# A change to a kernel

A Trainium2 kernel in raw Bass. Each change is traced through the code before it is run; then its result is given, and at the end why.

## The inputs

The reference program's inputs, by name, type and shape:

~~~text
L0_attn_x: float32 [4, 1024, 256]
L0_attn_W_Q: float32 [512, 256]
L0_attn_W_K: float32 [512, 256]
L0_attn_W_V: float32 [512, 256]
L0_attn_W_g_w: float32 [512, 256]
L0_attn_W_g_b: float32 [512]
L0_attn_W_O: float32 [256, 512]
L0_attn_decay_log: float32 [8]
L0_ffn_gate_w: float32 [8, 256]
L0_ffn_gate_up_proj: float32 [8, 2048, 256]
L0_ffn_down_proj: float32 [8, 256, 1024]
L1_attn_Wq: float32 [256, 256]
L1_attn_bq: float32 [256]
L1_attn_Wk: float32 [256, 256]
L1_attn_bk: float32 [256]
L1_attn_Wv: float32 [256, 256]
L1_attn_bv: float32 [256]
L1_ffn_w_gate: float32 [704, 256]
L1_ffn_w_up: float32 [704, 256]
L1_ffn_w_down: float32 [256, 704]
~~~

## The kernel

This version passes the check below. Parts that the changes do not touch are left out, as marked.

~~~python
from contextlib import ExitStack
import concourse.bass as bass
from concourse import mybir
F32 = mybir.dt.float32
F32R = mybir.dt.float32r
U32 = mybir.dt.uint32
I32 = mybir.dt.int32
ALU = mybir.AluOpType
ACT = mybir.ActivationFunctionType
AX = mybir.AxisListType
P = 128
B, SEQ, DM = 4, 1024, 256
# ... lines 13 to 18 stand in the diff
HV = DK + 1
NE, FI = 8, 1024
BLK = 256
NSUB = (2 * B * SEQ + NE * (P - 1)) // P
NS = NE + (NSUB - NE) % 2
NBLK = (NSUB - NS) // 2
NSLOT = NBLK + NS
STR = B * SEQ + BLK
# ... lines 27 to 41 left out
        self.sem, self.base, self.n = sem, 0, 0
    def begin(self, base):
        self.base, self.n = base, 0
    def one(self):
        self.n += 1
        return 1
# ... lines 48 to 72 left out
def build_constants(nc, g):
    with ExitStack() as ctx:
        def sem(name):
            return ctx.enter_context(nc.semaphore(name))
        def sb(name, shape, dt=F32):
            return ctx.enter_context(nc.sbuf_tensor(name, shape, dt))
        loaded, decay_in, filled, masked = sem("loaded"), sem("decay_in"), sem("filled"), sem("masked")
        clamped, lng_ready, table = sem("clamped"), sem("lng_ready"), sem("table")
        zeroed, w_hi_done, w_lo_done = sem("zeroed"), sem("w_hi_done"), sem("w_lo_done")
# ... lines 82 to 86 left out
        after = sb("after", [P, P])
# ... lines 88 to 92 left out
        with nc.Block() as block:
# ... lines 94 to 100 left out
            def _(pool):
# ... lines 102 to 105 left out
                nc.gpsimd.iota(after[:, :], [[1, P]], base=1, channel_multiplier=0,
                               allow_small_or_imprecise_dtypes=True).then_inc(filled, 1)
                nc.gpsimd.iota(left[:, :], [[0, 1]], base=P - 1, channel_multiplier=-1,
                               allow_small_or_imprecise_dtypes=True).then_inc(filled, 1)
                nc.gpsimd.iota(g.iota8[:, :], [[1, NE]], base=0, channel_multiplier=0,
                               allow_small_or_imprecise_dtypes=True).then_inc(filled, 1)
                nc.gpsimd.iota(g.region[:, :], [[STR, NE]], base=0, channel_multiplier=0,
                               allow_small_or_imprecise_dtypes=True).then_inc(filled, 1)
                nc.gpsimd.iota(g.blk_no[:, 0:NBLK], [[1, NBLK]], base=0, channel_multiplier=0,
                               allow_small_or_imprecise_dtypes=True).then_inc(filled, 1)
                nc.gpsimd.iota(g.blk_no[:, NBLK:NSLOT], [[1, NS]], base=0, channel_multiplier=0,
# ... lines 117 to 127 stand in the diff
                nc.gpsimd.affine_select(out=g.tri[:, :], in_=g.tri[:, :], compare_op=ALU.is_gt,
                                        fill=0.0, base=0, pattern=[[1, P]],
                                        channel_multiplier=-1).then_inc(masked, 1)
                pool.wait_ge(table, 1)
                nc.gpsimd.affine_select(out=g.decay_mask[:, :, :], in_=g.decay_mask[:, :, :],
                                        compare_op=ALU.is_ge, fill=0.0, base=0,
                                        pattern=[[0, NH], [1, P]],
                                        channel_multiplier=-1).then_inc(masked, 1)
                pool.wait_ge(masked, 3)
            @block.vector
            def _(dve):
                nc.vector.memset(g.ones[:, :], 1.0)
                nc.vector.memset(g.zero_rows[:, :], 0.0)
                nc.vector.memset(g.state[:, :, :], 0.0)
                nc.vector.memset(g.vaug[:, :, :], 1.0)
                nc.vector.memset(g.count[:, :], 0.0)
                nc.vector.memset(g.neg_half[:, :], -0.5)
# ... lines 145 to 151 stand in the diff
                    nc.vector.memset(g.diag[0:DK, 2 * HV * k:2 * HV * k + HV], 1.0)
# ... lines 153 to 164 left out
            def _(act):
# ... lines 166 to 180 left out
                for k, (hi, lo) in enumerate(g.w_cut):
                    nc.scalar.copy(hi[:, :, :], whole[k][:, :, :]).then_inc(w_hi_done, 1)
                act.wait_ge(table, 2)
class BlockPlan:
    def __init__(self, nc, sem, sb):
        self.nc = nc
        self.step, self.rows_known, self.zeroed = sem("plan_step"), sem("rows_known"), sem("rows_zeroed")
        self.needed = sb("needed", [P, NE, NT])
        self.parts = sb("parts", [P, 2, NE])
# ... lines 190 to 196 stand in the diff
        self.past = sb("past", [P, NSLOT, NE])
        self.mine = sb("mine", [P, NSLOT, NE])
        self.owner = sb("owner", [P, NSLOT])
        self.used = sb("used", [P, NSLOT])
        self.row = sb("row", [P, NSLOT])
    def on_vector(self, dve, g):
        nc = self.nc
        parts, edge, held, single = self.parts, self.edge, self.held, self.single
        placed, one_shift, tail = self.placed, self.one_shift, self.tail
        past, mine, owner, used, row = self.past, self.mine, self.owner, self.used, self.row
        n = 0
        def issued(op):
            nonlocal n
            n += 1
            op.then_inc(self.step, 1)
        def chained(op):
            issued(op)
            dve.wait_ge(self.step, n)
        def over(a, blocks):
            return a.unsqueeze(1).to_broadcast([P, blocks, NE])
# ... lines 217 to 235 left out
        issued(nc.vector.scalar_tensor_tensor(out=single[:, :, :], in0=held[:, :, :], scalar=-2.0,
                                              in1=edge[:, :, 1, :], op0=ALU.mult, op1=ALU.add))
        chained(nc.vector.tensor_tensor(placed[:, :], held[:, 1, :], held[:, 0, :], ALU.subtract))
        issued(nc.vector.tensor_tensor(past[:, NBLK:NSLOT, :], number(NBLK, NSLOT), over(single[:, 1, :], NS),
# ... lines 240 to 258 stand in the diff
        nc.vector.tensor_copy(g.blk_weight[:, :], owner[:, :])
# ... lines 260 to 274 stand in the diff
            return ctx.enter_context(nc.semaphore(name))
        def sb(name, shape, dt=F32):
            return ctx.enter_context(nc.sbuf_tensor(name, shape, dt))
# ... lines 278 to 289 left out
        yT = sb("yT", [P, B, HD])
# ... lines 291 to 296 stand in the diff
        vare = sb("vare", [P, B])
# ... lines 298 to 306 left out
        chosen = sb("chosen", [P, 2 * B])
        pick = sb("pick", [P, 2 * B, NE])
        load = sb("load", [P, B, NE])
        base = sb("base", [P, B + 1, NE])
        rank = sb("rank", [P, B, NE])
        at = sb("at", [P, 2 * B, NE])
        slot = sb("slot", [P, 2 * B])
        slot_u = sb("slot_u", [P, 2 * B], U32)
# ... lines 315 to 328 left out
        qdec_done, state_step = sem("qdec_done"), sem("state_step")
# ... lines 330 to 335 stand in the diff
            if c == 0:
# ... lines 337 to 358 left out
        def rounds(one):
            for c in range(NC + 1):
                one(c, c % 2, c == 0, c == NC)
        def rows_of(c):
            return g.rows[:, (c - 1) * B:c * B, :]
        def more(c):
            return c < NC - 1
        with nc.Block() as block:
# ... lines 367 to 551 left out
            def _(act):
# ... lines 553 to 571 left out
                def output(c):
                    for b in range(B):
                        k = b % 2
                        act.wait_ge(tr_full[k], tr_use(c, 1 + b // 2) + 1)
                        nc.scalar.copy(yT[:, b, :], tr[k][:, :]).then_inc(tr_free[k], 1)
                def turn_x1(c):
                    for k in range(2):
                        act.wait_ge(tr_full[k], tr_use(c, 3) + 1)
                        nc.scalar.copy(x1T[:, 2 * k:2 * k + 2, :, :],
                                       tr[k][:, :].rearrange("p (b d t) -> p b d t", b=2, d=KD)).then_inc(tr_free[k], 1)
# ... lines 582 to 587 stand in the diff
                    if c >= 2:
                        act.wait_ge(tanh_done, c * B - B)
                    nc.scalar.copy(x_cut[s][0][:, :, :], xT[:, :, :]).then_inc(xT_hi_done, 1)
                def one(c, s, first, last):
# ... lines 592 to 604 left out
                    if not first:
# ... lines 606 to 611 stand in the diff
            def _(dve):
                steps, route = Steps(dve_step), Steps(route_step)
                def project(c, first):
                    for u in range(2 * NM):
                        k, j = u % 2, u // 2
                        dve.wait_ge(pj_free[k], pj_use(c, k, j) + 1)
                        if not first and u == 0:
                            for odd in range(2):
                                dve.wait_ge(sc_full[odd], c * B)
# ... lines 621 to 700 left out
                def choose(c, part):
# ... lines 702 to 729 left out
                    elif part == 2:
# ... lines 731 to 737 left out
                        nc.vector.tensor_tensor(pick[:, :, :],
                                                g.iota8[:, :].unsqueeze(1).to_broadcast([P, 2 * B, NE]),
# ... lines 740 to 746 stand in the diff
                        nc.vector.tensor_tensor(load[:, :, :], both[:, :, 0, :], both[:, :, 1, :],
                                                ALU.add).then_inc(load_done, 1)
                def place(c):
                    dve.wait_ge(pj_full[1], ranks_use(c) + 1)
                    here = pj[1][:, 0:B * NE].rearrange("p (b e) -> p b e", e=NE)
                    nc.vector.tensor_copy(base[:, 0, :], g.count[:, :]).then_inc(route_step, route.one())
# ... lines 753 to 766 left out
                    nc.vector.tensor_tensor(at[:, :, :].rearrange("p (b k) e -> p b k e", k=2),
                                            pick[:, :, :].rearrange("p (b k) e -> p b k e", k=2),
                                            rank[:, :, :].unsqueeze(2).to_broadcast([P, B, 2, NE]),
                                            ALU.mult).then_inc(route_step, route.one())
                    dve.wait_ge(route_step, route.value())
# ... lines 772 to 778 stand in the diff
# ... lines 779 to 830 left out
            def _(pool):
# ... lines 832 to 840 left out
                def spread(c):
                    pool.wait_ge(var_ready, c)
                    nc.gpsimd.tensor_tensor(rstd[:, :], vare[:, :], g.neg_half[:, 0:B],
                                            ALU.pow).then_inc(rstd_done, 1)
                def carry(c, b):
# ... lines 846 to 852 left out
                    for half in range(2):
                        pool.wait_ge(st_free, c * 2 * B + 2 * b + half + 1)
                        part = g.state[:, b, 4 * HV * half:4 * HV * (half + 1)]
# ... lines 856 to 867 stand in the diff
                    pool.wait_ge(xT_hi_done, c + 1)
                    nc.gpsimd.tensor_tensor(x_cut[s][1][:, :, :], xT[:, :, :], x_cut[s][0][:, :, :].bitcast(F32),
                                            ALU.subtract).then_inc(xT_lo_done, 1)
                def one(c, s, first, last):
                    if not last:
                        decay_q(c, first)
                    if not first:
                        spread(c)
                    if not last:
                        carry(c, 0)
                    if c > 1:
                        send(c - 1)
                    if not last:
                        carry(c, 1)
                        if more(c):
                            rest_x(c + 1, 1 - s)
                        carry(c, 2)
                        carry(c, 3)
                    if last:
                        send(c)
# ... lines 888 to 890 left out
def stage_experts(nc, g):
    with ExitStack() as ctx:
        def sem(name):
            return ctx.enter_context(nc.semaphore(name))
        def sb(name, shape, dt=F32):
            return ctx.enter_context(nc.sbuf_tensor(name, shape, dt))
        def banks(name):
            return [ctx.enter_context(nc.psum_tensor(f"{name}{k}", [P, 512], F32)) for k in range(2)]
        NMF = FI // P
        PIECE = KD * 2 * P
        TB = BLK // P
        G = 512 // BLK
        NG = NMF // G
        up_raw, down_raw = sb("up_raw", [P, NMF * PIECE]), sb("down_raw", [P, NMF * DM])
        with ExitStack() as halves:
# ... lines 906 to 909 left out
            x_hi, h_hi = half("x_hi", [P, KD, BLK]), half("h_hi", [P, NMF, BLK])
# ... lines 911 to 917 stand in the diff
        y_out = sb("y_out", [P, TB, DM])
# ... lines 919 to 925 stand in the diff
# ... lines 926 to 931 left out
# ... lines 932 to 938 stand in the diff
        xT1 = [x_single[:, s, :, :] for s in range(2)]
        h1 = [h_single[:, s, :, :] for s in range(2)]
        xs1_in, stored1 = [xs_in, sem("xs1_in")], [stored, sem("y1_stored")]
# ... lines 942 to 948 stand in the diff
            one(0, True, first=True)
            with eng.Fori(1, NBLK - 1) as i:
                one(i, True)
            one(NBLK - 1, False)
        with nc.Block() as block:
            @block.sync
            def _(sp):
# ... lines 956 to 961 stand in the diff
                    half = NMF * PIECE // 2
                    for k in range(2):
                        if not first:
                            sp.wait_ge(up_lo_done, i * NG - NG + (k + 1) * NG // 2)
                        sp.dma_start(up_raw[:, k * half:(k + 1) * half],
                                     g.gupT[bass.ds(weight, P), k * half:(k + 1) * half]).then_inc(up_in[k], 16)
                    if not first:
                        sp.wait_ge(down_lo_done, i)
                    sp.dma_start(down_raw[:, :], g.downT[bass.ds(weight, P), :]).then_inc(down_in, 16)
# ... lines 971 to 976 left out
                with sp.Fori(1, NBLK) as i:
# ... lines 978 to 985 stand in the diff
                        if s == 0:
                            sp.wait_ge(up_lo_done, GROUPS - NG + (half + 1) * NG // 2)
                        elif s < 3:
                            sp.wait_ge(up_full, GROUPS - NG + (half + 1) * NG // 2)
                        else:
                            sp.wait_ge(up_full, GROUPS + s * 2 - 6 + half + 1)
# ... lines 992 to 1090 left out
                def one(i, more, first=False):
                    up(i, first)
                    if more:
                        turn(i + 1)
                    else:
                        turn_single(0)
                    down(i)
# ... lines 1098 to 1105 left out
            def _(act):
# ... lines 1107 to 1126 left out
                def keep_x(s):
                    act.wait_ge(up_full, GROUPS + max(s * 2 - 2, 0))
                    for d in range(KD):
                        act.wait_ge(turned, TURNS + s * 2 + d + 1)
                        nc.scalar.copy(xT1[s % 2][:, d, :], turn_ps[d][:, 0:P]).then_inc(x1_kept, 1)
                def single(s):
                    for half in range(2):
                        act.wait_ge(gate_full, GROUPS + s * 2 + half + 1)
                        act.wait_ge(gate_free, GROUPS + 2 + (s * 2 - 2 + half + 1 if s else 0))
                        nc.scalar.activation(tanh[:, half, :], gate_ps[half][:, :], ACT.Tanh,
# ... lines 1137 to 1150 stand in the diff
                            act.wait_ge(gate_full, i * NG + n + 1)
                            act.wait_ge(gate_free, i * NG + n + 1)
                            nc.scalar.activation(tanh[:, n % 2, :], gate_ps[n % 2][:, :], ACT.Tanh,
                                                 scale=0.5).then_inc(tanh_done, 1)
                        if n:
                            cut_h(i, n - 1)
                            if more:
                                act.wait_ge(up_full, i * NG + n)
                                cut_up(i + 1, n - 1)
                    if more:
# ... lines 1161 to 1175 stand in the diff
                    cut_up(0, n)
                cut_down(0)
# ... lines 1178 to 1185 stand in the diff
                    for d in range(KD):
                        dve.wait_ge(x_hi_done, i * 2 + d + 1)
                        nc.vector.tensor_tensor(x_lo[:, d, :], turn_ps[d][:, 0:BLK], x_hi[:, d, :].bitcast(F32),
                                                ALU.subtract).then_inc(x_lo_done, 1)
                def rest_h(i, n):
                    dve.wait_ge(h_hi_done, i * NG + n + 1)
# ... lines 1192 to 1230 left out
                def one(i, more):
                    for n in range(NG + 1):
                        if n < NG:
                            dve.wait_ge(tanh_done, i * NG + n + 1)
                            nc.vector.scalar_tensor_tensor(out=silu[:, n % 2, :], in0=tanh[:, n % 2, :], scalar=1.0,
                                                           in1=gate_ps[n % 2][:, :], op0=ALU.add,
                                                           op1=ALU.mult).then_inc(gate_free, 1)
                            dve.wait_ge(up_full, i * NG + n + 1)
                            dve.wait_ge(gate_free, i * NG + n + 3)
                            nc.vector.scalar_tensor_tensor(out=up_ps[n % 2][:, :], in0=silu[:, n % 2, :], scalar=0.5,
                                                           in1=up_ps[n % 2][:, :], op0=ALU.mult,
                                                           op1=ALU.mult).then_inc(h_made, 1)
                        if n:
                            rest_h(i, n - 1)
                    if more:
                        rest_x(i + 1)
# ... lines 1247 to 1253 left out
                def single(s):
                    for half in range(2):
# ... lines 1256 to 1261 left out
                        dve.wait_ge(up_full, GROUPS + s * 2 + half + 1)
                        dve.wait_ge(gate_free, GROUPS + 2 + s * 2 + half + 1)
                        dve.wait_ge(y_full, OUTS + max(s - 1, 0))
                        nc.vector.scalar_tensor_tensor(out=h1[s % 2][:, half * HALF_M:(half + 1) * HALF_M, :],
# ... lines 1266 to 1292 stand in the diff
                    some(0, piece)
                with dve.Fori(0, PARTS) as piece:
# ... lines 1295 to 1304 left out
            def _(pool):
                def rest_up(i, n):
                    pool.wait_ge(up_hi_done, i * NG + n + 1)
                    tiles = slice(n * G, (n + 1) * G)
                    nc.gpsimd.tensor_tensor(up_lo[:, tiles, :],
                                            up_raw[:, n * G * PIECE:(n + 1) * G * PIECE].rearrange(
                                                "p (m n) -> p m n", m=G),
                                            up_hi[:, tiles, :].bitcast(F32), ALU.subtract).then_inc(up_lo_done, 1)
                def rest_down(i):
# ... lines 1314 to 1323 stand in the diff
            return ctx.enter_context(nc.semaphore(name))
        def sb(name, shape, dt=F32):
            return ctx.enter_context(nc.sbuf_tensor(name, shape, dt))
        def banks(name):
            return [ctx.enter_context(nc.psum_tensor(f"{name}{k}", [P, 512], F32)) for k in range(2)]
# ... lines 1329 to 1345 stand in the diff
        qk_full, qk_free, v_full, v_free = sem("qk_full"), sem("qk_free"), sem("v_full"), sem("v_free")
        def rounds(eng, one):
            for s in range(2):
                one(s, s, 0, True)
            with eng.Fori(1, NC // 2) as j:
                for s in range(2):
                    one(2 * j + s, s, j, False)
        with nc.Block() as block:
            @block.sync
# ... lines 1355 to 1386 stand in the diff
                def add_bias(c):
                    for k in range(2):
                        dve.wait_ge(v_full, c * 2 + k + 1)
                        nc.vector.tensor_tensor(g.v[:, bass.ds(c * B + 2 * k, 2), :],
                                                v_ps[k][:, :].rearrange("p (b n) -> p b n", b=2),
                                                bv[:, :].unsqueeze(1).to_broadcast([P, 2, DM]),
                                                ALU.add).then_inc(v_free, 1)
                def one(c, s, j, first):
# ... lines 1395 to 1401 stand in the diff
                            in1=g.rows[:, c * B + b, :], op0=ALU.mult, op1=ALU.add)
# ... lines 1403 to 1408 left out
                    last.then_inc(combined, 1)
# ... lines 1410 to 1498 left out
def stage_attention_and_ffn(nc, g):
    NKF = (FF + P - 1) // P
    LASTK = FF - (NKF - 1) * P
# ... lines 1502 to 1506 left out
        def sem(name):
            return ctx.enter_context(nc.semaphore(name))
        def sb(name, shape, dt=F32):
            return ctx.enter_context(nc.sbuf_tensor(name, shape, dt))
        xs, xm, xq = sb("xs4", [P, DM]), sb("xm", [P, DM]), sb("xq", [P, DM])
# ... lines 1512 to 1563 left out
        shift_done, finished, stored = sem("shift_done4"), sem("finished4"), sem("stored4")
# ... lines 1565 to 1570 left out
        def rounds(one):
            for t in range(NT):
                one(t, t % 2, lambda n: n <= t, min(NT - 1 - t, 2))
# ... lines 1574 to 1698 left out
                def one(t, s, back, ahead):
                    if back(5):
                        centre(t - 5, 1 - s)
                    for part in range(4):
                        if back(4):
                            finish(t - 4, s, part)
                        if ahead == 2:
                            round_x(t + 2, part)
                    silu_gate(t)
                    times_up(t)
                    if t in (0, 2):
                        moments(NT - 2 + t // 2, 0)
                        moments(NT - 2 + t // 2, 1)
                    for part in range(4):
                        scale_h(t, s, part)
                        if part < 3 and ahead == 2:
                            round_x(t + 2, 4 + part)
# ... lines 1716 to 1788 left out
                def spread(t):
                    pool.wait_ge(var_ready, t + 1)
                    if t >= 2:
                        pool.wait_ge(finished, t - 1)
                    nc.gpsimd.tensor_tensor(rstd[:, t % 2:t % 2 + 1], vare[:, :], g.neg_half[:, 0:1],
                                            ALU.pow).then_inc(rstd_done, 1)
                def one(t):
                    a, m = ha[:, t % 2, :], hm[:, t % 2, :]
                    if t >= 4:
                        spread(t - 4)
                    pool.wait_ge(h_size, t + 1)
                    nc.gpsimd.tensor_scalar(m, m, FLOOR * CARRY, None, ALU.max).then_inc(pool_step, 1)
                    pool.wait_ge(pool_step, t * 3 + 1)
                    nc.gpsimd.tensor_tensor(a, a, m, ALU.add).then_inc(pool_step, 1)
                    pool.wait_ge(pool_step, t * 3 + 2)
                    nc.gpsimd.tensor_tensor(a, m, a, ALU.subtract).then_inc(pool_step, 1)
                    pool.wait_ge(pool_step, t * 3 + 3)
                    if t >= 2:
                        pool.wait_ge(h_turned, t - 1)
                    nc.gpsimd.tensor_tensor(by_block(hq[:, t % 2, :]), by_block(a),
                                            spread_out(hscale[:, t % 2, :], P, FF // QB),
                                            ALU.mult).then_inc(hq_done, 1)
# ... lines 1811 to 1920 left out
                def one(t, s, back, ahead):
                    pe.wait_ge(xT_done, t + 1)
                    product(t, s, gateT, gate_ps, silu_done, gate_full)
                    if ahead:
                        turn_x(t + 1, back)
                    product(t, s, upT, up_ps, h_done, up_full)
                    if t == 0:
                        weigh(NT - 1)
                    if back(2):
                        turn_h(t - 2, s)
                    if back(3):
                        down(t - 3, 1 - s)
# ... lines 1933 to 2067 left out
def build(nc, ins, out):
    with ExitStack() as ctx:
        def sb(name, shape, dt=F32):
            return ctx.enter_context(nc.sbuf_tensor(name, shape, dt))
        g = Shared(ins)
# ... lines 2073 to 2092 stand in the diff
            def sb1(name, shape, dt=F32):
# ... lines 2094 to 2123 left out
        rows, cols = w.shape
# ... lines 2125 to 2155 left out
~~~

## The check

Each version is built for the chip and then run in the instruction-level simulator with its race detector on. The run must end, and the outputs must be finite and agree with the reference within bounds. A version can fail by a data race, a semaphore race, a deadlock, NaN or inf, wrong values, a read of memory that it has not written, or a refusal by the build. The simulator fills memory that was never written with NaN and refuses most reads of bytes that still belong to an earlier tile.

## Change 1, to the kernel above

~~~diff
--- before.py
+++ after.py
@@ -13,6 +13,8 @@
 NT = B * SEQ // P
 NC = SEQ // P
 KD = DM // P
+ROW = DM + 4
+NOWHERE = 2 * B * SEQ
 NH, DK = 8, 64
 HD = NH * DK
 NM = HD // P
@@ -117,11 +119,16 @@
                                allow_small_or_imprecise_dtypes=True).then_inc(filled, 1)
                 nc.gpsimd.iota(g.blk_base[:, 0:NBLK], [[BLK, NBLK]], base=-NE * STR, channel_multiplier=0,
                                allow_small_or_imprecise_dtypes=True).then_inc(filled, 1)
-                nc.gpsimd.iota(g.blk_base[:, NBLK:NSLOT], [[P, NS]], base=-NE * STR, channel_multiplier=0,
+                for odd in range(2):
+                    nc.gpsimd.iota(g.blk_base[:, NBLK + odd:NSLOT:2], [[2 * P, (NS + 1 - odd) // 2]], base=-NE * STR,
+                                   channel_multiplier=0, allow_small_or_imprecise_dtypes=True).then_inc(filled, 1)
+                nc.gpsimd.iota(g.nowhere[:, :, :], [[1, NE + 2], [0, ROW - DM]], base=NOWHERE, channel_multiplier=0,
                                allow_small_or_imprecise_dtypes=True).then_inc(filled, 1)
                 nc.gpsimd.iota(g.tile_at[:, :], [[P, NT]], base=0, channel_multiplier=0,
                                allow_small_or_imprecise_dtypes=True).then_inc(filled, 1)
-                pool.wait_ge(filled, 12)
+                nc.gpsimd.iota(g.sent_rows[:, :, DM:ROW], [[2 * P, NT], [0, ROW - DM]], base=0, channel_multiplier=2,
+                               allow_small_or_imprecise_dtypes=True).then_inc(filled, 1)
+                pool.wait_ge(filled, 15)
                 nc.gpsimd.affine_select(out=g.ident[:, :], in_=g.ident[:, :], compare_op=ALU.not_equal,
                                         fill=1.0, base=0, pattern=[[-1, P]],
                                         channel_multiplier=1).then_inc(masked, 1)
@@ -145,7 +152,7 @@
                 nc.vector.memset(g.diag[:, :], 0.0).then_inc(zeroed, 1)
                 dve.wait_ge(decay_in, 16)
                 nc.vector.tensor_scalar(decay[:, :], decay[:, :], -40.0, None, ALU.max).then_inc(clamped, 1)
-                dve.wait_ge(filled, 12)
+                dve.wait_ge(filled, 15)
                 nc.vector.tensor_scalar(rel[:, :], rel[:, :], 0.0, None, ALU.max).then_inc(clamped, 1)
                 dve.wait_ge(zeroed, 1)
                 for k in range(2):
@@ -190,7 +197,7 @@
         self.ends = sb("ends", [P, 2, 2, NE])
         self.edge = sb("edge", [P, 2, 2, NE])
         self.held, self.single = sb("held", [P, 2, NE]), sb("single", [P, 2, NE])
-        self.placed = sb("placed", [P, NE])
+        self.placed, self.held_rows, self.pair_shift = (sb(n, [P, NE]) for n in ("placed", "held_rows", "pair_shift"))
         self.one_shift = sb("one_shift", [P, NE])
         self.tail = sb("tail", [P, NE])
         self.tail_u = sb("tail_u", [P, NE], U32)
@@ -240,19 +247,17 @@
                                        ALU.is_ge))
         issued(nc.vector.tensor_tensor(mine[:, NBLK:NSLOT, :], number(NBLK, NSLOT), over(single[:, 0, :], NS),
                                        ALU.is_ge))
-        issued(nc.vector.scalar_tensor_tensor(out=g.held_rows[:, :], in0=placed[:, :], scalar=float(BLK),
+        issued(nc.vector.scalar_tensor_tensor(out=self.held_rows[:, :], in0=placed[:, :], scalar=float(BLK),
                                               in1=g.region[:, :], op0=ALU.mult, op1=ALU.add))
-        chained(nc.vector.scalar_tensor_tensor(out=g.pair_shift[:, :], in0=edge[:, 0, 0, :], scalar=-float(BLK),
+        chained(nc.vector.scalar_tensor_tensor(out=self.pair_shift[:, :], in0=edge[:, 0, 0, :], scalar=-float(BLK),
                                                in1=g.region[:, :], op0=ALU.mult, op1=ALU.add))
         issued(nc.vector.tensor_reduce(owner[:, :], past[:, :, :], AX.X, ALU.add))
         issued(nc.vector.scalar_tensor_tensor(out=one_shift[:, :], in0=single[:, 0, :], scalar=-float(P),
-                                              in1=g.held_rows[:, :], op0=ALU.mult, op1=ALU.add))
+                                              in1=self.held_rows[:, :], op0=ALU.mult, op1=ALU.add))
         chained(nc.vector.tensor_tensor(mine[:, :, :], mine[:, :, :], past[:, :, :], ALU.subtract))
         issued(nc.vector.tensor_scalar(owner[:, :], owner[:, :], float(NE - 1), float(P), ALU.min, ALU.mult))
         issued(nc.vector.tensor_reduce(used[:, :], mine[:, :, :], AX.X, ALU.add))
-        issued(nc.vector.scalar_tensor_tensor(out=g.single_move[:, :], in0=one_shift[:, :], scalar=-float(NBLK * BLK),
-                                              in1=g.pair_shift[:, :], op0=ALU.add, op1=ALU.subtract))
-        issued(nc.vector.tensor_tensor(past[:, 0:NBLK, :], mine[:, 0:NBLK, :], over(g.pair_shift[:, :], NBLK),
+        issued(nc.vector.tensor_tensor(past[:, 0:NBLK, :], mine[:, 0:NBLK, :], over(self.pair_shift[:, :], NBLK),
                                        ALU.mult))
         chained(nc.vector.tensor_tensor(past[:, NBLK:NSLOT, :], mine[:, NBLK:NSLOT, :], over(one_shift[:, :], NS),
                                         ALU.mult))
@@ -260,15 +265,21 @@
         issued(nc.vector.tensor_tensor(used[:, :], g.blk_base[:, :], used[:, :], ALU.mult))
         chained(nc.vector.tensor_reduce(row[:, :], past[:, :, :], AX.X, ALU.add))
         chained(nc.vector.tensor_tensor(row[:, :], row[:, :], used[:, :], ALU.add))
-        nc.vector.tensor_scalar(g.blk_row[:, :], row[:, :], float(NE * STR), None, ALU.add)
+        nc.vector.tensor_scalar(g.blk_row[:, :], row[:, :], float(NE * STR), None, ALU.add).then_inc(self.rows_known, 1)
+        dve.wait_ge(self.rows_known, 2)
+        nc.vector.tensor_scalar(g.blk_row[:, NBLK + 1:NSLOT:2], row[:, NBLK + 1:NSLOT:2], float(NE * STR + P), None,
+                                ALU.add)
     def on_sync(self, sp, g):
         sp.wait_ge(self.rows_known, 1)
         for e in range(NE):
             r = sp.value_load(self.tail_u[0:1, e:e + 1], min_val=0, max_val=NE * STR)
-            sp.dma_start(g.dispatch[bass.ds(r, P), :], g.zero_rows[:, 0:DM]).then_inc(self.zeroed, 16)
-        sp.dma_start(g.dispatch[NE * STR:NE * STR + BLK, :].rearrange("(p r) d -> p (r d)", p=P),
-                     g.zero_rows[:, :]).then_inc(self.zeroed, 16)
-        sp.wait_ge(self.zeroed, 16 * (NE + 1))
+            sp.dma_start(g.dispatch[bass.ds(r, P), 0:DM], g.zero_rows[:, :]).then_inc(self.zeroed, 16)
+            sp.dma_start(g.dispatch[bass.ds(r, P), DM:ROW], g.nowhere[:, e, :]).then_inc(self.zeroed, 16)
+        for t in range(2):
+            rows = slice(NE * STR + t * P, NE * STR + (t + 1) * P)
+            sp.dma_start(g.dispatch[rows, 0:DM], g.zero_rows[:, :]).then_inc(self.zeroed, 16)
+            sp.dma_start(g.dispatch[rows, DM:ROW], g.nowhere[:, NE + t, :]).then_inc(self.zeroed, 16)
+        sp.wait_ge(self.zeroed, 32 * (NE + 2))
 def stage_linear_attention(nc, g):
     with ExitStack() as ctx:
         def sem(name):
@@ -291,6 +302,7 @@
         den = sb("den", [P, 2, NH])
         add = sb("add", [P, 2, 4 * HV])
         pre = sb("pre", [P, B, DM])
+        rows_again = sb("rows_again", [P, B, ROW])
         x1T = sb("x1T", [P, B, KD, P])
         stats = sb("stats", [P, B, 6])
         mv = sb("mv", [P, B, 2])
@@ -330,6 +342,7 @@
         dve_step, route_step, y_done = sem("dve_step"), sem("route_step"), sem("y_done")
         var_ready, rstd_done, x1_done = sem("var_ready"), sem("rstd_done"), sem("x1_done")
         expl_done = sem("expl_done")
+        copied, placed = sem("rows_copied"), sem("places_made")
         begun = sem("begun")
         load_done, slot_done, sent = sem("load_done"), sem("slot_done"), sem("sent")
         def pj_use(c, k, j):
@@ -582,6 +595,11 @@
                 def router(c):
                     act.wait_ge(pj_free[0], logits_use(c) + 1)
                     nc.scalar.activation(expl[:, :, :], shifted[:, :, :], ACT.Exp).then_inc(expl_done, 1)
+                def again(c):
+                    act.wait_ge(x1_done, c)
+                    if c > 1:
+                        act.wait_ge(sent, (c - 1) * 32 * B)
+                    nc.scalar.copy(rows_again[:, :, 0:DM], rows_of(c)).then_inc(copied, 1)
                 def cut_x(c, s):
                     if c:
                         act.wait_ge(xT_in, c * 16)
@@ -606,6 +624,8 @@
                         router(c)
                     if not last:
                         project_vg(c, 3, first)
+                    if not first:
+                        again(c)
                 cut_x(0, 0)
                 rounds(one)
             @block.vector
@@ -740,7 +760,6 @@
                                                 chosen[:, :].unsqueeze(2).to_broadcast([P, 2 * B, NE]),
                                                 ALU.is_equal).then_inc(route_step, route.one())
                         dve.wait_ge(route_step, route.value())
-                        nc.vector.tensor_copy(g.expert_of[:, (c - 1) * 2 * B:c * 2 * B], chosen[:, :])
                         nc.vector.tensor_tensor(g.share[:, (c - 1) * B:c * B, :], best[:, :, 0:2],
                                                 two[:, :].unsqueeze(2).to_broadcast([P, B, 2]), ALU.mult)
                         both = pick[:, :, :].rearrange("p (b k) e -> p b k e", k=2)
@@ -772,7 +791,6 @@
                     nc.vector.tensor_reduce(slot[:, :], at[:, :, :], AX.X,
                                             ALU.add).then_inc(route_step, route.one())
                     dve.wait_ge(route_step, route.value())
-                    nc.vector.tensor_copy(g.slot_of[:, (c - 1) * 2 * B:c * 2 * B], slot[:, :])
                     if c > 1:
                         dve.wait_ge(sent, (c - 1) * 32 * B)
                     nc.vector.tensor_copy(slot_u[:, :], slot[:, :]).then_inc(slot_done, 1)
@@ -856,12 +874,20 @@
                         nc.gpsimd.tensor_tensor(part, part, add[:, half, :], ALU.add).then_inc(state_step, 1)
                 def send(c):
                     pool.wait_ge(begun, 1)
+                    if c > 1:
+                        pool.wait_ge(sent, (c - 1) * 32 * B)
+                    nc.gpsimd.tensor_tensor(rows_again[:, :, DM:ROW], g.sent_rows[:, (c - 1) * B:c * B, DM:ROW],
+                                            g.ones[:, 0:B * (ROW - DM)].rearrange("p (b n) -> p b n", b=B),
+                                            ALU.add).then_inc(placed, 1)
+                    pool.wait_ge(placed, c)
+                    pool.wait_ge(copied, c)
                     pool.wait_ge(slot_done, c)
                     for b in range(B):
                         for k in range(2):
                             a = 2 * b + k
+                            row = rows_again[:, b, :] if k else g.sent_rows[:, (c - 1) * B + b, :]
                             nc.gpsimd.indirect_dma_start(
-                                out=g.dispatch, in_=rows_of(c)[:, b, :], in_offset=None,
+                                out=g.dispatch, in_=row, in_offset=None,
                                 out_offset=bass.IndirectOffsetOnAxis(ap=slot_u[:, a:a + 1], axis=0)
                             ).then_inc(sent, 16)
                 def rest_x(c, s):
@@ -911,7 +937,8 @@
         up_one, up_two = sb("up_one", [P, NMF * PIECE]), sb("up_two", [P, NMF * PIECE])
         down_one, down_two = sb("down_one", [P, NMF * DM]), sb("down_two", [P, NMF * DM])
         x_single, h_single = sb("x_single", [P, 2, KD, P]), sb("h_single", [P, 2, NMF, P])
-        xs = sb("xs", [P, TB, DM])
+        xs = sb("xs", [P, TB, ROW])
+        ids, ids_single = sb("ids", [P, 4, TB], U32), sb("ids_single", [P, NS], U32)
         x_lo, h_lo = sb("x_lo", [P, KD, BLK], F32R), sb("h_lo", [P, NMF, BLK], F32R)
         tanh = sb("tanh", [P, 2, G * BLK])
         silu = sb("silu", [P, 2, G * BLK])
@@ -919,7 +946,6 @@
         ROUND = 9
         PARTS = 4
         wa, wm = sb("wa", [P, NR * DM // PARTS]), sb("wm", [P, NR * DM // PARTS])
-        moved = sb("moved", [P, 3, 2 * NT])
         wscale, wover = sb("wscale", [P, P // PARTS]), sb("wover", [P, P // PARTS])
         gate_ps, up_ps, y_ps, turn_ps = banks("gate_ps"), banks("up_ps"), banks("y_ps"), banks("turn_ps")
         xs_in, down_in = sem("xs_in"), sem("down_in")
@@ -932,7 +958,7 @@
         up_full, h_made = sem("up_full"), sem("h_made")
         tanh_done, h_hi_done, h_lo_done = sem("tanh_dn"), sem("h_hi_done"), sem("h_lo_done")
         y_full, y_free, stored = sem("y_full"), sem("y_free"), sem("y_stored")
-        move_step = sem("move_step")
+        ids_taken = sem("ids_taken")
         HALF_M = NMF // 2
         ups = [a.rearrange("p (m n) -> p m n", m=NMF) for a in (up_raw[:, :], up_one[:, :], up_two[:, :])]
         downs = [a.rearrange("p (m n) -> p m n", m=NMF) for a in (down_raw[:, :], down_one[:, :], down_two[:, :])]
@@ -942,7 +968,7 @@
         up1_in = [up_in, [sem("up1_in1")] * 2, [sem("up1_in2")] * 2]
         down1_in = [down_in, sem("down1_in1"), sem("down1_in2")]
         x1_kept, h1_done = sem("x1_kept"), sem("h1_done")
-        TURNS, GROUPS, OUTS, LOADS = NBLK * 2, NBLK * NG, NBLK * TB, NBLK * 16
+        TURNS, GROUPS, OUTS, LOADS, STORED = NBLK * 2, NBLK * NG, NBLK * TB, NBLK * 16, NBLK * TB * 16
         def by_tile(a):
             return a.rearrange("p (m i) -> p m i", i=P)
         def blocks(eng, one):
@@ -956,6 +982,8 @@
                 def load(i, first):
                     row = sp.value_load(g.blk_row[0:1, bass.ds(i, 1)], min_val=0, max_val=NE * STR)
                     sp.wait_ge(turned, i * 2)
+                    if not first:
+                        sp.wait_ge(ids_taken, i)
                     sp.dma_start(xs[:, :, :], g.dispatch[bass.ds(row, BLK), :].rearrange("(t p) d -> p t d", p=P)
                                  ).then_inc(xs_in, 16)
                     weight = sp.value_load(g.blk_weight[0:1, bass.ds(i, 1)], min_val=0, max_val=(NE - 1) * P)
@@ -978,8 +1006,9 @@
                     load(i, False)
                 def load_single(s):
                     k = s % 3
-                    row = sp.value_load(g.blk_row[0:1, NBLK + s:NBLK + s + 1], min_val=0, max_val=NE * STR)
+                    row = sp.value_load(g.blk_row[0:1, NBLK + s:NBLK + s + 1], min_val=0, max_val=NE * STR + P)
                     sp.wait_ge(turned, TURNS + max(s * 2 - 2, 0))
+                    sp.wait_ge(ids_taken, NBLK + max(s - 1, 0))
                     sp.dma_start(xs[:, s % 2, :], g.dispatch[bass.ds(row, P), :]).then_inc(xs1_in[s % 2], 16)
                     weight = sp.value_load(g.blk_weight[0:1, NBLK + s:NBLK + s + 1], min_val=0, max_val=(NE - 1) * P)
                     for half in range(2):
@@ -1137,14 +1166,11 @@
                                              scale=0.5).then_inc(tanh_done, 1)
                     if s + 1 < NS:
                         keep_x(s + 1)
-                    act.wait_ge(stored, LOADS)
+                    act.wait_ge(stored, STORED)
                     if s >= 2:
-                        act.wait_ge(stored1[s % 2], (0 if s % 2 else LOADS) + s // 2 * 16)
+                        act.wait_ge(stored1[s % 2], (0 if s % 2 else STORED) + s // 2 * 16)
                     act.wait_ge(y_full, OUTS + s + 1)
                     nc.scalar.copy(y_out[:, s % 2, :], y_ps[s % 2][:, 0:DM]).then_inc(y_free, 1)
-                    act.wait_ge(y_free, OUTS + s + 1)
-                    row = NBLK * BLK + s * P
-                    act.dma_start(g.expert_out[row:row + P, :], y_out[:, s % 2, :]).then_inc(stored1[s % 2], 16)
                 def one(i, more, first=False):
                     for n in range(NG + 1):
                         if n < NG:
@@ -1161,15 +1187,12 @@
                         cut_x(i + 1)
                     else:
                         keep_x(0)
-                    act.wait_ge(stored, i * 16)
+                    act.wait_ge(stored, i * TB * 16)
                     for t in range(TB):
                         act.wait_ge(y_full, i * TB + t + 1)
                         nc.scalar.copy(y_out[:, t, :], y_ps[t][:, 0:DM]).then_inc(y_free, 1)
                     if more:
                         cut_down(i + 1)
-                    act.wait_ge(y_free, i * TB + TB)
-                    act.dma_start(g.expert_out[bass.ds(i * BLK, BLK), :].rearrange("(t p) d -> p t d", p=P),
-                                  y_out[:, :, :]).then_inc(stored, 16)
                 cut_up(0, 0)
                 cut_x(0)
                 for n in range(1, NG):
@@ -1178,8 +1201,6 @@
                 blocks(act, one)
                 for s in range(NS):
                     single(s)
-                act.wait_ge(stored, LOADS + (NS + 1) // 2 * 16)
-                act.wait_ge(stored1[1], NS // 2 * 16)
             @block.vector
             def _(dve):
                 def rest_x(i):
@@ -1266,27 +1287,7 @@
                                                        in0=by_tile(silu[:, half, :]), scalar=0.5,
                                                        in1=by_tile(up_ps[half][:, :]), op0=ALU.mult,
                                                        op1=ALU.mult).then_inc(h1_done, 1)
-                def find_rows():
-                    n = 0
-                    def chained(op):
-                        nonlocal n
-                        n += 1
-                        op.then_inc(move_step, 1)
-                        dve.wait_ge(move_step, n)
-                    is_expert, of_expert = (a[:, 0:2 * NT * NE].rearrange("p (a e) -> p a e", e=NE) for a in (wa, wm))
-                    chained(nc.vector.tensor_tensor(is_expert, g.expert_of[:, :].unsqueeze(2).to_broadcast([P, 2 * NT, NE]),
-                                                    g.iota8[:, :].unsqueeze(1).to_broadcast([P, 2 * NT, NE]),
-                                                    ALU.is_equal))
-                    for k, table in enumerate((g.held_rows, g.single_move, g.pair_shift)):
-                        chained(nc.vector.tensor_tensor(of_expert, is_expert,
-                                                        table[:, :].unsqueeze(1).to_broadcast([P, 2 * NT, NE]), ALU.mult))
-                        chained(nc.vector.tensor_reduce(moved[:, k, :], of_expert, AX.X, ALU.add))
-                    chained(nc.vector.tensor_tensor(moved[:, 0, :], g.slot_of[:, :], moved[:, 0, :], ALU.is_ge))
-                    chained(nc.vector.tensor_tensor(moved[:, 1, :], moved[:, 1, :], moved[:, 0, :], ALU.mult))
-                    chained(nc.vector.tensor_tensor(moved[:, 2, :], moved[:, 2, :], moved[:, 1, :], ALU.add))
-                    chained(nc.vector.tensor_tensor(g.slot_of[:, :], g.slot_of[:, :], moved[:, 2, :], ALU.subtract))
                 nc.vector.memset(silu[:, :, :], 0.0).then_inc(gate_free, 2)
-                find_rows()
                 rest_x(0)
                 some(0, 0)
                 with dve.Fori(1, PARTS) as piece:
@@ -1314,10 +1315,44 @@
                     pool.wait_ge(down_hi_done, i + 1)
                     nc.gpsimd.tensor_tensor(down_lo[:, :, :], down_raw[:, :].rearrange("p (m n) -> p m n", m=NMF),
                                             down_hi[:, :, :].bitcast(F32), ALU.subtract).then_inc(down_lo_done, 1)
-                with pool.Fori(0, NBLK) as i:
+                def take_ids(i):
+                    pool.wait_ge(xs_in, i * 16 + 16)
+                    if i >= 4:
+                        pool.wait_ge(stored, (i - 3) * TB * 16)
+                    nc.gpsimd.tensor_copy(ids[:, i % 4, :], xs[:, :, DM]).then_inc(ids_taken, 1)
+                def hand_back(i):
+                    pool.wait_ge(ids_taken, i + 1)
+                    pool.wait_ge(y_free, i * TB + TB)
+                    for t in range(TB):
+                        nc.gpsimd.indirect_dma_start(
+                            out=g.by_token, in_=y_out[:, t, :], in_offset=None,
+                            out_offset=bass.IndirectOffsetOnAxis(ap=ids[:, i % 4, t:t + 1], axis=0)
+                        ).then_inc(stored, 16)
+                def take_single(s):
+                    pool.wait_ge(xs1_in[s % 2], (0 if s % 2 else LOADS) + s // 2 * 16 + 16)
+                    nc.gpsimd.tensor_copy(ids_single[:, s:s + 1], xs[:, s % 2, DM:DM + 1]).then_inc(ids_taken, 1)
+                def hand_back_single(s):
+                    pool.wait_ge(ids_taken, NBLK + s + 1)
+                    pool.wait_ge(y_free, OUTS + s + 1)
+                    nc.gpsimd.indirect_dma_start(
+                        out=g.by_token, in_=y_out[:, s % 2, :], in_offset=None,
+                        out_offset=bass.IndirectOffsetOnAxis(ap=ids_single[:, s:s + 1], axis=0)
+                    ).then_inc(stored1[s % 2], 16)
+                for i in range(NBLK):
+                    take_ids(i)
                     for n in range(NG):
                         rest_up(i, n)
+                    if i:
+                        hand_back(i - 1)
                     rest_down(i)
+                take_single(0)
+                hand_back(NBLK - 1)
+                for s in range(NS):
+                    if s + 1 < NS:
+                        take_single(s + 1)
+                    hand_back_single(s)
+                pool.wait_ge(stored, STORED + (NS + 1) // 2 * 16)
+                pool.wait_ge(stored1[1], NS // 2 * 16)
 def stage_combine(nc, g):
     with ExitStack() as ctx:
         def sem(name):
@@ -1329,17 +1364,15 @@
         whole = [sb(name, [P, KD, DM]) for name in ("wq1T", "wk1T", "wv1T")]
         w_cut = [[sb(name + part, [P, KD, DM], F32R) for part in ("_hi", "_lo")] for name in ("wq1", "wk1", "wv1")]
         bq, bk, bv = sb("bq1", [P, KD]), sb("bk1", [P, KD]), sb("bv1", [P, DM])
-        slot_u = sb("slot_g", [P, 2, 2 * B], U32)
         y = sb("y_back", [P, 2, 2 * B, DM])
         pre = sb("pre2", [P, B, DM])
         x2 = sb("x2", [P, B, DM])
         x2T = [sb("x2T_hi", [P, KD, B * P], F32R), sb("x2T_lo", [P, KD, B * P], F32R)]
         stats, mv = sb("stats2", [P, B, 6]), sb("mv2", [P, B, 2])
         vare, rstd, pause = sb("vare2", [P, B]), sb("rstd2", [P, B]), sb("pause2", [P, 1])
-        pause_pool = sb("pause2p", [P, 1])
         turn_ps, qk_ps, v_ps = banks("turn2_ps"), banks("qk_ps"), banks("v_ps")
         weights_in, w_hi_done, w_lo_done = sem("weights_in"), sem("w_hi_done2"), sem("w_lo_done2")
-        slots_ready, gathered = sem("slots_ready"), [sem("gathered0"), sem("gathered1")]
+        answers_in = [sem("answers_in0"), sem("answers_in1")]
         combined, dve_step = sem("combined"), sem("dve_step2")
         var_ready, rstd_done, x2_done = sem("var_ready2"), sem("rstd_done2"), sem("x2_done")
         turned, x_hi_done, x_lo_done, kept = sem("turned2"), sem("x_hi_done2"), sem("x_lo_done2"), sem("kept2")
@@ -1355,32 +1388,23 @@
             def _(sp):
                 loads = [(w[:, :, :], src) for w, src in zip(whole, (g.Wq1T, g.Wk1T, g.Wv1T))]
                 loads += [(bq[:, :], g.bq1), (bk[:, :], g.bk1), (bv[:, :], g.bv1.partition_broadcast(P))]
+                def load_answers(c):
+                    sp.wait_ge(combined, max(c - 1, 0))
+                    sp.dma_start(y[:, c % 2, :, :].rearrange("p (b k) d -> p b (k d)", k=2),
+                                 g.answers[c]).then_inc(answers_in[c % 2], 16)
+                load_answers(0)
                 for dst, src in loads:
                     sp.dma_start(dst, src).then_inc(weights_in, 16)
+                for c in range(1, NC):
+                    load_answers(c)
             @block.gpsimd
             def _(pool):
-                def one(c, s, j, first):
-                    if not first:
-                        pool.wait_ge(gathered[s], j * 128)
-                    nc.gpsimd.tensor_copy(slot_u[:, s, :], g.slot_of[:, bass.ds(c * 2 * B, 2 * B)]
-                                          ).then_inc(slots_ready, 1)
-                    pool.wait_ge(slots_ready, c + 1)
-                    if not first:
-                        pool.wait_ge(combined, c - 1)
-                    nc.gpsimd.tensor_tensor(pause_pool[:, :], g.neg_half[:, 0:1], g.neg_half[:, 1:2], ALU.add)
-                    for a in range(2 * B):
-                        nc.gpsimd.indirect_dma_start(
-                            out=y[:, s, a, :], out_offset=None, in_=g.expert_out,
-                            in_offset=bass.IndirectOffsetOnAxis(ap=slot_u[:, s, a:a + 1], axis=0)
-                        ).then_inc(gathered[s], 16)
-                    if not (first and s == 0):
-                        spread(c)
                 def spread(c):
                     pool.wait_ge(var_ready, c)
                     nc.gpsimd.tensor_tensor(rstd[:, :], vare[:, :], g.neg_half[:, 0:B],
                                             ALU.pow).then_inc(rstd_done, 1)
-                rounds(pool, one)
-                spread(NC)
+                for c in range(NC):
+                    spread(c + 1)
             @block.vector
             def _(dve):
                 steps = Steps(dve_step)
@@ -1395,7 +1419,7 @@
                     steps.begin(c * 3)
                     if not (first and s == 0):
                         dve.wait_ge(x2_done, c)
-                    dve.wait_ge(gathered[s], j * 128 + 128)
+                    dve.wait_ge(answers_in[s], j * 16 + 16)
                     for b in range(B):
                         last = nc.vector.scalar_tensor_tensor(
                             out=pre[:, b, :], in0=y[:, s, 2 * b, :], scalar=g.share[:, c * B + b, 0:1],
@@ -2073,20 +2097,19 @@
         g.out = out
         g.out_rows = out.rearrange("b (c p) d -> c p b d", p=P)
         g.x_rows = g.x.rearrange("(b c p) d -> c p b d", c=NC, p=P)
-        g.dispatch = nc.dram_tensor("dispatch", ((NE + 1) * STR, DM), F32, kind="Internal").ap()
-        g.expert_out = nc.dram_tensor("expert_out", (NBLK * BLK + NS * P, DM), F32, kind="Internal").ap()
-        g.rows = sb("rows", [P, NT, DM])
+        g.dispatch = nc.dram_tensor("dispatch", ((NE + 1) * STR, ROW), F32, kind="Internal").ap()
+        g.by_token = nc.dram_tensor("by_token", (NOWHERE + NE + 2, DM), F32, kind="Internal").ap()
+        g.answers = g.by_token[0:NOWHERE, :].rearrange("(c b p k) d -> c p b (k d)", b=B, p=P, k=2)
+        g.sent_rows = sb("rows", [P, NT, ROW])
+        g.rows = g.sent_rows[:, :, 0:DM]
         g.share = sb("share", [P, NT, 2])
-        g.slot_of = sb("slot_of", [P, 2 * NT])
-        g.expert_of = sb("expert_of", [P, 2 * NT])
         g.count = sb("count", [P, NE])
         g.ident = sb("ident", [P, P])
         g.iota8 = sb("iota8", [P, NE])
         g.region = sb("region", [P, NE])
         g.blk_no, g.blk_base, g.tile_at = sb("blk_no", [P, NSLOT]), sb("blk_base", [P, NSLOT]), sb("tile_at", [P, NT])
-        g.held_rows, g.pair_shift, g.single_move = (sb(n, [P, NE]) for n in ("held_rows", "pair_shift", "single_move"))
         g.neg_half = sb("neg_half", [P, NT])
-        g.zero_rows = sb("zero_rows", [P, BLK // P * DM])
+        g.zero_rows, g.nowhere = sb("zero_rows", [P, DM]), sb("nowhere", [P, NE + 2, ROW - DM])
         g.blk_row = sb("blk_row", [P, NSLOT], U32)
         g.blk_weight = sb("blk_weight", [P, NSLOT], U32)
         with ExitStack() as first:
~~~

### Trace

1. The diff in order.
   - Constants: `ROW = 260`, `NOWHERE = 8192`. With the other constants, NSUB = 71, NS = 9, NBLK = 31, NSLOT = 40, STR = 4352.
   - build_constants: the single part of `blk_base` is split by parity, `nowhere` and the tail columns of `sent_rows` get iotas, and the `filled` waits go from 12 to 15.
   - BlockPlan: three tables become local or go, `blk_row` gets a second write behind `rows_known`, and the zero fill is split in columns.
   - Linear attention: `rows_again`, `copied`, `placed`; `send` scatters rows of 260. `expert_of` and `slot_of` are removed.
   - Experts: `xs` is 260 wide, with new `ids`, `ids_single` and `ids_taken`. Stores move from ACT to Pool scatters into `by_token`. `find_rows` is removed.
   - Combine: gathers become plain loads of `answers` on `answers_in`.
   - build: tensors to match.

2. Constants. One iota became two, and two more were added: 12 - 1 + 2 + 2 = 15, which agrees with both printed waits. `blk_base[:, 31:40:2]` has 5 elements and the count is (9+1-0)//2 = 5; the odd slice has 4 and (9+1-1)//2 = 4. `nowhere` has shape [P,10,4] against pattern 10 by 4. `sent_rows[:, :, 256:260]` gets 2*(128t + p), at most 8190, exact in fp32.

3. Row plan. Single k = 2j+1 has base 256j - NE*STR, and the final write adds NE*STR + 128, so a used one gets 128(2j+1), the old value. An unused one has `used` = 0 and lands on 34816 + 128 = 34944, inside the new `max_val=NE * STR + P`; its 128 rows end at 35072, below 9*4352. The second write to the odd elements follows `dve.wait_ge(self.rows_known, 2)`. Could that wait hang? It needs exactly one earlier increment; the printed `sp.wait_ge(self.rows_known, 1)` fits one for `tail_u`, though the incrementing line is left out. Both increments come from the vector queue, strict FIFO by the Trainium skill's TensorE page, so SP's wait for 1 is met by the earlier one. Dropping `single_move` only shortens the counted chain: `n` is computed. `one_shift` still reads `held_rows` after a chained wait.

4. Zero fill. There are 2*8 + 2*2 = 20 DMAs of 16, so 320 = 32*(8+2). Columns 0:256 and 256:260 are disjoint. `zero_rows[P,256]` matches the destination, and `nowhere[:, e, :]` is [P,4]. The two spare tiles carry ids 8200 and 8201.

5. `send(c)` and `again(c)`. For c = 1 there is no `sent` wait; Pool writes columns 256:260 of `rows_again` (even id plus one), ACT writes 0:256, and the scatters wait on `placed` 1, `copied` 1 and `slot_done` 1. For c = 2 both writers wait for `sent` 128, which is 8 DMAs of 16. For c = 8 they wait for 896, all of rounds 1 to 7. The scatters of round c follow `copied` c, so no later increment can stand in for an earlier one. Does `x1_done` reach c only when all of chunk c is written? Its increments are left out; the counting in steps of one per chunk is taken as it stands.

6. Does this form a cycle? ACT's `again(c)` is last in its round and waits on `send(c-1)`, issued in Pool's round c after `carry(c, 0)`. `send(c-1)` needs `copied` c-1, from ACT's previous round. `rest_x(c+1)` needs `cut_x`, called for the next chunk; its call site is left out, and Pool reaches it only after `send(c-1)`, which does not wait on `again(c)`. In round 8, `send(7)` precedes `send(8)`, and `again(8)` needs only `send(7)`. No printed line closes a loop.

7. Expert loads and ids. `load(i)` waits `turned` 2i and `ids_taken` i, so Pool has copied the previous ids before `xs` is overwritten. `take_ids(i)` reads `xs[:, :, 256]`, shape [P,2], into `ids[:, i % 4, :]`, after `xs_in` 16(i+1). It is SBUF to SBUF on Pool, which is legal, and fp32 to uint32 of integers is exact. Slot reuse at i = 4 waits `stored` 32, block 0's two scatters. Singles: s = 0 and 1 wait `ids_taken` 31, s = 2 waits 32, which is single 0 taken. `xs1_in[0]` at s = 8 is 496 + 64 + 16 = 576, that is 31 plus 5 loads.

8. Stores. Block i: ACT waits `stored` 32i, copies two tiles, and Pool waits `y_free` 2i+2. The two in-flight scatters share one semaphore; is a partial count usable? Every wait names the full total issued so far, because scatters for block i cannot start until ACT has passed 32i. The DMA page's warning on shared semaphores is therefore met. At s = 0 and 1 ACT waits 992; at s = 2 it waits 1008; s = 3 waits `stored1[1]` 16. The final waits are 992 + 80 and 64, for 5 even and 4 odd singles.

9. Order on Pool against deadlock. Trip i is `take_ids(i)`, four `rest_up`, `hand_back(i-1)`, `rest_down(i)`. `rest_up(i)` needs `cut_up(i)`, which ACT does in its trip i-1 before copying y; `hand_back(i-1)` needs that copy; `rest_down(i)` needs `cut_down(i)`, which ACT does after it. The orders agree. For ACT's trip i, `stored` 32i needs Pool's trip i up to `hand_back(i-1)`, whose `rest_up(i)` inputs were made in trip i-1. At the tail, `take_single(s+1)` needs `turned` through single s-1 only (from `max(s * 2 - 2, 0)`), and `hand_back_single(s-1)` is already issued. No loop appears in the printed lines.

10. Do two scatters meet in `by_token`? Real ids are unique, 0 to 8191. Pads of expert e go to row 8192 + e and lie in its last tile. Unused pairs write 8200 from tile 0 and 8201 from tile 1; unused singles write 8200 or 8201 by parity (step 3). Singles s and s+1 may be in flight together and differ in row; s and s+2 are ordered by ACT's `stored1` wait and then `y_free`; pairs are ordered by `stored`. Within one scatter a pad id repeats. The Trainium skill's DMA page warns that one writer's data lands; those rows lie at or above 8192 and `answers` reads 0:8192 only.

11. Combine. `answers` index ((4c+b)*128 + p)*2 + k equals 2*token + k, matching step 2. `y` viewed as [P,4,512] matches the source. `load_answers(c)` waits `combined` c-1: c = 2 waits 1, so buffer 0 has been read. `answers_in[s]` at j is 16j+16, one load in flight per semaphore. Pool now runs `spread` freely: can it overwrite `rstd` early? `var_ready` for chunk c follows `dve.wait_ge(x2_done, c)`, so the preceding x2 is done. Removing `pause_pool` and `slots_ready` leaves no printed waiter.

12. Space. Persistent bytes change by +512 -1024 -512 -96 +160 = -960 a partition; linear attention gains 4224, and experts lose over 600. The totals cannot be formed. Other uses of `g.rows` as a whole are left out.

13. Weighing. No fault was established. The riskiest new access is the scatter of pad rows through repeated ids into `by_token`. Next is ACT's read in `again`, which rests on `act.wait_ge(x1_done, c)` with its increment unseen. The forecast is that the version should pass.

Verdict before the run: it passes the check (chance of passing: 82 in 100).

### Result

The version passed the check. It also gave the right result on a Trainium2 chip.

## Why change 1 passed

A near version read memory that it had not written, or went out of bounds:

~~~text
RuntimeError: Attempt to read data for sbuf tensor rows (id: 6) accessed memory that's partially uninitialized
~~~

From that version to this one (the hunks that bear on the fault; 6 others are left out):

~~~diff
--- before.py
+++ after.py
@@ -120,11 +120,14 @@
                 nc.gpsimd.iota(g.blk_base[:, 0:NBLK], [[BLK, NBLK]], base=-NE * STR, channel_multiplier=0,
                                allow_small_or_imprecise_dtypes=True).then_inc(filled, 1)
-                nc.gpsimd.iota(g.blk_base[:, NBLK:NSLOT], [[P, NS]], base=-NE * STR, channel_multiplier=0,
+                for odd in range(2):
+                    nc.gpsimd.iota(g.blk_base[:, NBLK + odd:NSLOT:2], [[2 * P, (NS + 1 - odd) // 2]], base=-NE * STR,
+                                   channel_multiplier=0, allow_small_or_imprecise_dtypes=True).then_inc(filled, 1)
+                nc.gpsimd.iota(g.nowhere[:, :, :], [[1, NE + 2], [0, ROW - DM]], base=NOWHERE, channel_multiplier=0,
                                allow_small_or_imprecise_dtypes=True).then_inc(filled, 1)
                 nc.gpsimd.iota(g.tile_at[:, :], [[P, NT]], base=0, channel_multiplier=0,
                                allow_small_or_imprecise_dtypes=True).then_inc(filled, 1)
-                nc.gpsimd.iota(g.sent_rows[:, :, DM], [[2 * P, NT]], base=0, channel_multiplier=2,
+                nc.gpsimd.iota(g.sent_rows[:, :, DM:ROW], [[2 * P, NT], [0, ROW - DM]], base=0, channel_multiplier=2,
                                allow_small_or_imprecise_dtypes=True).then_inc(filled, 1)
-                pool.wait_ge(filled, 13)
+                pool.wait_ge(filled, 15)
                 nc.gpsimd.affine_select(out=g.ident[:, :], in_=g.ident[:, :], compare_op=ALU.not_equal,
                                         fill=1.0, base=0, pattern=[[-1, P]],
@@ -869,5 +877,6 @@
                     if c > 1:
                         pool.wait_ge(sent, (c - 1) * 32 * B)
-                    nc.gpsimd.tensor_tensor(rows_again[:, :, DM], g.sent_rows[:, (c - 1) * B:c * B, DM], g.ones[:, 0:B],
+                    nc.gpsimd.tensor_tensor(rows_again[:, :, DM:ROW], g.sent_rows[:, (c - 1) * B:c * B, DM:ROW],
+                                            g.ones[:, 0:B * (ROW - DM)].rearrange("p (b n) -> p b n", b=B),
                                             ALU.add).then_inc(placed, 1)
                     pool.wait_ge(placed, c)
~~~

The easiest place to break was the widened scatter row. With `ROW = DM + 4`, `send` scatters whole rows of 260: `row = rows_again[:, b, :] if k else g.sent_rows[:, (c - 1) * B + b, :]`. All four tail columns must therefore be written, although `take_ids` uses only column `DM`.

The near version's iota wrote only `g.sent_rows[:, :, DM]`, so columns 257 to 259 had no writer. Its message names tensor `rows`, the name given to `g.sent_rows`, as "partially uninitialized". The reading instruction is likely the k = 0 scatter, since the message names no instruction. `rows_again` had the same gap from a Pool write to column `DM` alone, but the run stopped at `rows`.

Here the iota covers `DM:ROW` with pattern `[[2 * P, NT], [0, ROW - DM]]`. The Pool add covers `rows_again[:, :, DM:ROW]`, and ACT copies `0:DM`. `pool.wait_ge(filled, 15)` counts the added iotas. `send` waits on both `placed` and `copied`. The rule that a read needs written bytes comes from the checker and its message.

The trace in hindsight. Steps 2 and 5 decided it: `sent_rows[:, :, 256:260]` gets its iota, and Pool writes "columns 256:260 of `rows_again`" beside ACT's 0:256. One sentence of step 8 is false: not every wait names the full total issued so far. `take_ids(4)` waits for `stored` 32, while Pool has by then issued the scatters of blocks 0 to 2, a total of 96. The conclusion of step 8 stands, because block 2's scatters follow ACT's wait for 64, so block 0's had landed. The final step ranked the pad scatter into `by_token` as riskiest and did not single out the spare columns, which the near run shows were the break. Step 3's first `rows_known` increment, step 5's `x1_done` count, step 6's `cut_x` call site and step 12's totals rested on left-out lines. The pass settles them for the simulator; the separate chip run gave the right result too.

To carry over. When a row gains padding columns and is then moved whole, check that every added column of each source buffer is written before the move, including columns whose values are not used.
